# A change to a kernel

A Trainium2 kernel in raw Bass. Each change is traced through the code before it is run; then its result is given, and at the end why.

## The inputs

From the reference program:

~~~python
kernel_name = 'mk_adj_resnorm_d2_adj_r2_4db42d'
_drawn_inputs = setup_inputs
def setup_inputs(seed: int=0):
    np.random.seed(seed)
    _w = jnp.asarray
    def _rec_inputs():
        import jax
        import jax.numpy as jnp
        _gk = jax.random.key(seed)
        x = -0.0002928 + 1 * jax.random.normal(jax.random.fold_in(_gk, 1), (4096, 256), jnp.float32)
        _w = (1.0 + jnp.arange(4096, dtype=jnp.float32)) ** (-0.5)
        _w = _w / _w.mean()
        _pij = jnp.clip(0.00195312 * _w[:, None] * _w[None, :], 0.0, 1.0)
        _a = jax.random.uniform(jax.random.fold_in(_gk, 2), (4096, 4096)) < _pij
        adj = _a.astype(jnp.int32)
        return (x, adj)
    x, adj = _rec_inputs()
    def _L0_gnn_setup():
        import jax, jax.numpy as jnp
        import numpy as np
        EPS = 1e-08
        key = jax.random.key(seed)
        k1, k2, k3 = jax.random.split(key, 3)
        N, IN_DIM, OUT_DIM = (4096, 256, 256)
        h = jax.random.normal(k1, (N, IN_DIM), dtype=jnp.float32)
        adj = jax.random.randint(k2, (N, N), 0, 2, dtype=jnp.int32)
        W = jax.random.normal(k3, (OUT_DIM, IN_DIM), dtype=jnp.float32) * (1.0 / np.sqrt(IN_DIM))
        return {'h': h, 'adj': adj, 'W': W}
    _L0_gnn_all = _L0_gnn_setup()
    _L0_gnn_in = {k: v for k, v in _L0_gnn_all.items() if k in ('W',)}
    del _L0_gnn_all
    def _L1_gnn_setup():
        import jax, jax.numpy as jnp
        import numpy as np
        N, D_IN, D_OUT = (4096, 256, 256)
        key = jax.random.key(seed)
        ks = jax.random.split(key, 8)
        scale_in = 1.0 / np.sqrt(D_IN)
        scale_cat = 1.0 / np.sqrt(2 * D_OUT)
        return {'x': jax.random.normal(ks[0], (N, D_IN), dtype=jnp.float32), 'adj': jax.random.randint(ks[1], (N, N), 0, 2, dtype=jnp.int32), 'W_self': jax.random.uniform(ks[2], (D_IN, D_OUT), jnp.float32, -scale_in, scale_in), 'b_self': jax.random.uniform(ks[3], (D_OUT,), jnp.float32, -scale_in, scale_in), 'W_nb': jax.random.uniform(ks[4], (D_IN, D_OUT), jnp.float32, -scale_in, scale_in), 'b_nb': jax.random.uniform(ks[5], (D_OUT,), jnp.float32, -scale_in, scale_in), 'W_comb': jax.random.uniform(ks[6], (2 * D_OUT, D_OUT), jnp.float32, -scale_cat, scale_cat), 'b_comb': jax.random.uniform(ks[7], (D_OUT,), jnp.float32, -scale_cat, scale_cat)}
    _L1_gnn_all = _L1_gnn_setup()
    _L1_gnn_in = {k: v for k, v in _L1_gnn_all.items() if k in ('W_self', 'b_self', 'W_nb', 'b_nb', 'W_comb', 'b_comb')}
    del _L1_gnn_all
    return {'x': x, 'adj': adj, 'L0_gnn_W': _L0_gnn_in['W'], 'L1_gnn_W_self': _L1_gnn_in['W_self'], 'L1_gnn_b_self': _L1_gnn_in['b_self'], 'L1_gnn_W_nb': _L1_gnn_in['W_nb'], 'L1_gnn_b_nb': _L1_gnn_in['b_nb'], 'L1_gnn_W_comb': _L1_gnn_in['W_comb'], 'L1_gnn_b_comb': _L1_gnn_in['b_comb']}
def setup_inputs(seed=0):
    import zlib
    import numpy as np
    out = dict(_drawn_inputs(seed))
    spreads = {}
    factors = {'L1_gnn_b_self': 6.225, 'L1_gnn_b_nb': 5.271, 'L1_gnn_b_comb': 3.169}
    for name, (base, spread) in spreads.items():
        noise = np.random.default_rng([zlib.crc32(name.encode()), seed]).standard_normal(out[name].shape)
        drawn = base * np.exp(spread * noise) if base else spread * noise
        out[name] = jnp.asarray(drawn.astype(out[name].dtype))
    for name, factor in factors.items():
        out[name] = (out[name] * factor).astype(out[name].dtype)
    return out
~~~

## The kernel

This version passes the check below. Parts that the changes do not touch are left out, as marked.

~~~python
from contextlib import ExitStack
import concourse.bass as bass
from concourse import mybir
F32, F16, F8, I32, U8 = (mybir.dt.float32, mybir.dt.float16, mybir.dt.float8e4, mybir.dt.int32,
                          mybir.dt.uint8)
ALU = mybir.AluOpType
ACT = mybir.ActivationFunctionType
AX = mybir.AxisListType
P = 128
N, D = 4096, 256
KD = D // P
NB = N // P
GB = 4
G = NB // GB
GW = GB * P
# ... lines 16 to 22 left out
AUG = D + 2
# ... lines 24 to 27 left out
FEAT_RANGE = 16384.0
NORM_SCALE = 2048.0
# ... lines 30 to 35 stand in the diff
        engine.wait_ge(semaphore, value)
def wait_apart(engine, semaphore, value, passed):
    wait(engine, semaphore, value)
# ... lines 39 to 43 left out
class Steps:
    def __init__(self, engine, semaphore, base):
        self.engine, self.semaphore, self.base, self.count = engine, semaphore, base, 0
    def step(self, instruction):
        instruction.then_inc(self.semaphore, 1)
        self.count += 1
        return self.base + self.count
    def join(self, value):
# ... lines 52 to 57 stand in the diff
    xT_v = xT.rearrange("(k p) i -> p k i", p=P)
    x_v = x.rearrange("(g q p) d -> g p q d", q=GB, p=P)
    out_v = out.rearrange("(b p) d -> b p d", p=P)
    adjT_v = adjT.rearrange("(c s p) i -> c p s i", s=GB, p=P)
    adj_diag_v = bass.AP(adjT.tensor, 0, [[N + 1, P], [P * (N + 1), NB]])
    ctx = ExitStack()
    with ctx:
        def sb(name, shape, dt):
            return ctx.enter_context(nc.sbuf_tensor(name, shape, dt))
        def sem(name):
            return ctx.enter_context(nc.semaphore(name))
        big = sb("big", [P, G, GB * (AUG + D) // 2], F32)
        big16 = big[:, :, :].bitcast(F16)
        def wh_of(g):
            return partial_of(g)[:, :, 0:D]
# ... lines 73 to 82 left out
        unitT_hi = sb("unitT_hi", [P, KD, N], F16)
        unitT_lo = sb("unitT_lo", [P, KD, N], F16)
        feat = sb("feat", [P, G, GB * (AUG + D)], F16)
        def feat_hi_of(g):
# ... lines 87 to 98 stand in the diff
        prob_lo = sb("prob_lo", [P, GB, GW], F16)
        adj_sb = sb("adj_sb", [P, 4, 2 * GW], I32)
        mask = sb("mask", [P, 4, 2 * GW], F8)
        mgroup = sb("mgroup", [P, 2, NB * GW], F8)
        setup_w = mgroup[:, 0, :].bitcast(F32)
        w_selfT_sb = setup_w[:, 0:KD * D].rearrange("p (k n) -> p k n", k=KD)
        w_nbT_sb = setup_w[:, KD * D:2 * KD * D].rearrange("p (k n) -> p k n", k=KD)
        w_comb_sb = setup_w[:, 2 * KD * D:4 * KD * D].rearrange("p (k n) -> p k n", k=2 * KD)
        early_x1T = mgroup[:, 1, :].bitcast(F16).rearrange("p (g h k i) -> p g h k i", g=EARLY, h=2, k=KD)
# ... lines 108 to 111 left out
        bias_col = sb("bias_col", [P, 2 * KD], F32)
        agg_rows = sb("agg_rows", [P, 2 * D], F32)
        bias_wide = agg_rows[:, :].rearrange("p (k m) -> p k m", k=2 * KD)
        bias_comb = sb("bias_comb", [1, D], F32)
        bias_bc = sb("bias_bc", [P, D], F32)
        ident = sb("ident", [P, P], F32)
        ident16 = sb("ident16", [P, P], F16)
        ones = sb("ones", [P, P], F32)
# ... lines 120 to 122 left out
        mixw = rows
# ... lines 124 to 132 left out
        norm = sb("norm", [P, NB], F32)
        norm_row = sb("norm_row", [NB, P], F32)
        adj_diag = sb("adj_diag", [P, NB], I32)
# ... lines 136 to 144 left out
        extremes = sb("extremes", [P, 2], F32)
        scale_row = sb("scale_row", [1, 4], F32)
        scales = sb("scales", [P, 2], F32)
# ... lines 148 to 154 left out
        deg = sb("deg", [P, GB], F32)
        rdeg = sb("rdeg", [P, GB], F32)
# ... lines 157 to 164 stand in the diff
            return ps[:, 2 + u, 0:width]
        def attn_ps(q, width):
            return ps[:, 4 + q, 0:width]
        def z_ps(slot, half):
            return ps[:, 2 * (1 - slot) + half, :]
        def own_ps(b):
            return ps[:, b % 2, 0:D]
        def agg_ps(q, width):
            return ps[:, 4 + q, 0:width]
# ... lines 174 to 181 left out
        setup_loaded = sem("setup_loaded")
        diag_loaded = sem("diag_loaded")
# ... lines 184 to 188 left out
        wh_copied = sem("wh_copied")
        pool_step = sem("pool_step")
        norm_ready = sem("norm_ready")
# ... lines 192 to 204 stand in the diff
        mix_extremes_ready = sem("mix_extremes_ready")
        mix_extremes_stored = sem("mix_extremes_stored")
        mix_extremes_loaded = sem("mix_extremes_loaded")
        mixw_ready = sem("mixw_ready")
        scale_row_ready = sem("scale_row_ready")
        scales_done = sem("scales_done")
        scales_ready = sem("scales_ready")
# ... lines 212 to 247 left out
        dve_step = sem("dve_step")
# ... lines 249 to 257 left out
        def _(sync):
            def load_xT(g):
                sync.dma_start(xT_sb[:, g % 4], xT_v[:, :, g * GW:(g + 1) * GW]).then_inc(xT_loaded[g % 4], 16)
# ... lines 261 to 265 left out
            def load_direct(a, b, m, slot):
                sync.dma_start(adj_sb[:, slot, :].rearrange("p (s i) -> p s i", s=2),
                               adjT_v[b, :, 2 * m:2 * m + 2, a * GW:(a + 1) * GW]).then_inc(adj_loaded[slot], 16)
            def load_turned(a, b, h, slot):
                sync.dma_start(adj_sb[:, slot, :].rearrange("p (s i) -> p s i", s=GB),
                               adjT_v[a, :, :, bass.ds(b * GW + h * HW, HW)]).then_inc(adj_loaded[slot], 16)
            def load_unit(a, b, m, slot):
                if m % 2 == 0:
                    load_direct(a, b, m // 2, slot)
                else:
                    load_turned(a, b, m // 2, slot)
            def store_direct(a, b, m, slot):
                sync.dma_start(mask_spill[a, :, bass.ds(b * GB + 2 * m, 2), :],
                               mask[:, slot, :].bitcast(U8).rearrange("p (s i) -> p s i", s=2)).then_inc(mask_stored[slot], 16)
# ... lines 280 to 300 stand in the diff
            def load_norms(a):
                sync.dma_start(norm_bc[:, a % 2, :], norm_row_dram[a * GB:(a + 1) * GB, :].rearrange("b p -> (b p)").partition_broadcast(P)).then_inc(norm_bc_loaded, 16)
            load_norms(0)
            def diagonal(a):
                t0, _, u0 = tiles_before(a)
                for m in range(2):
                    slot = (u0 + m) % 4
# ... lines 308 to 312 left out
            def pair(a, b, last):
                t0, u0 = tiles_before(a)[0] + GB, tiles_before(a)[2] + 2
                for m in range(4):
                    slot = (u0 + m) % 4
                    wait_apart(sync, prob_ready, (b - a - 1) * STEP_TILES + (t0 + 2 * m + 2), sync_passed)
                    if not last:
                        load_unit(a, b + 1, m, slot)
                    elif m < 2:
                        load_direct(a + 1, a + 1, m, slot)
                    elif a + 2 < G:
                        load_unit(a + 1, a + 2, m - 2, slot)
                    wait_apart(sync, mask_ready, (b - a - 1) * 4 + (u0 + m + 1), sync_passed)
                    if m % 2 == 0:
                        store_direct(a, b, m // 2, slot)
                    else:
                        store_turned(a, b, m // 2, slot)
            def load_mgroup(ig, slot):
                sync.dma_start(mgroup[:, slot, :].bitcast(U8), mask_spill[ig].rearrange("p b i -> p (b i)")).then_inc(mgroup_loaded[slot], 16)
            def store_x1(a):
                sync.wait_ge(x1_ready, (a + 1) * GB)
                wait(sync, x1h_stored, 16 * 2 * a)
# ... lines 334 to 343 left out
            for a in range(G):
                if a + 1 < G:
# ... lines 346 to 353 stand in the diff
                if a == G - 1:
                    sync.wait_ge(score_done, G * NB)
                    for g in range(EARLY, G - 2):
                        load_x1T(g)
                wait(sync, summed_ready, a * GB)
# ... lines 359 to 371 left out
            for i in range(4):
                sync.wait_ge(mask_stored[i], 16 * (G * NB // 2 // 4))
# ... lines 374 to 388 left out
        def _(pool):
# ... lines 390 to 401 left out
            def norms(g):
# ... lines 403 to 408 left out
                pool.tensor_tensor(norm[:, cols], nsq[:, cols], rnorm[:, cols], ALU.mult).then_inc(pool_step, 1)
                pool.wait_ge(pool_step, g * 3 + 3)
                pool.tensor_tensor(unit_mul[:, cols], rnorm[:, cols], unit_scale[:, :], ALU.mult).then_inc(norm_ready, 1)
# ... lines 412 to 426 left out
        def _(act):
            def squares(g):
                act.wait_ge(wh_copied, g + 1)
                wait(act, nsq_ready, g)
                for b in range(GB):
# ... lines 432 to 445 stand in the diff
            squares(1)
            unit_heads(0)
            def setup_out(n, to, bank, width):
                act.wait_ge(setup_done, n + 1)
                act.wait_ge(nsq_ready, G)
                act.activation(to, ps[:, bank, 0:width], ACT.Copy).then_inc(setup_copied, 1)
            for g in range(1, G):
# ... lines 453 to 463 stand in the diff
                with act.If(eps_matters == 1):
                    wait_apart(act, score_damped, f + 1, act_passed)
                wait_apart(act, score_done, t + 1, act_passed)
                wait(act, prob_ready, t - since + 1)
                act.activation(expo[:, r, first:], score_ps(r)[:, first:], ACT.Exp,
                               scale=1.0 / (UNIT_SCALE * UNIT_SCALE)).then_inc(exp_ready, 1)
            def heads(t, s):
                act.wait_ge(prob_ready, t + 1)
                wait(act, attn_done, t - GB + 1)
                act.activation(prob_hi[:, s, :], prob[:, s, :], ACT.Copy, scale=PROB_SCALE).then_inc(prob_hi_ready, 1)
            def unit_mask(u_slot, s, stored):
                wait_apart(act, mask_stored[u_slot], stored, act_passed)
                act.activation(mask[:, u_slot, :], prob[:, s:s + 2, :].rearrange("p r i -> p (r i)"), ACT.Sign,
                               saturate=False).then_inc(mask_ready, 1)
# ... lines 478 to 488 stand in the diff
                        unit_mask(u % 4, j - 1, 16 * (u // 4))
            def pair(a, b):
                t0, f0, u0 = (first + more for first, more in zip(tiles_before(a), (GB, GB, 2)))
                n = b - a - 1
                tile = lambda j: n * STEP_TILES + (t0 + j)
                act.wait_ge(mirror_done, (a + 1) * (GB - 1))
                exponentials(tile(0), n * GB + f0, 0, GB)
                exponentials(tile(1), n * GB + (f0 + 1), 1, GB)
                for j in range(STEP_TILES):
                    if j == 2:
                        exponentials(tile(4), n * GB + (f0 + 2), 2, GB + 2)
                    heads(tile(j), j % GB)
                    if j == 3:
                        exponentials(tile(5), n * GB + (f0 + 3), 3, GB + 2)
                    if j % 2:
                        m = j // 2
                        unit_mask((u0 + m) % 4, (j - 1) % GB, n * 16 + 16 * ((u0 + m) // 4))
# ... lines 506 to 517 left out
            def value_heads(g):
                for u in range(2):
                    act.wait_ge(z_done, 2 * g + u + 1)
                    act.activation(z_hi_of(g)[:, 2 * u:2 * u + 2, 0:D], z_ps(g % 2, u).rearrange("p (b d) -> p b d", b=2),
                                   ACT.Copy, scale=VALUE_SCALE).then_inc(z_hi_ready, 1)
            def x1_head(a, q):
                act.wait_ge(rows_ready, a * GB + q + 1)
                act.activation(x1_hi_of(a)[:, q, :], x1_of(a)[:, q, :], ACT.Copy, scale=NORM_SCALE).then_inc(x1_hi_ready, 1)
# ... lines 526 to 539 left out
        def _(dve):
            def widen_biases():
                dve.wait_ge(setup_loaded, 16 * 6)
                dve.wait_ge(ones_ready, 2)
                for k in range(2 * KD):
                    ins = dve.tensor_scalar(bias_wide[:, k, :], ones[:, :], bias_col[:, k:k + 1], None, ALU.mult)
                ins.then_inc(bias_wide_ready, 1)
            def copy_wh(g):
                dve.wait_ge(wh_done, g + 1)
                dve.tensor_copy(wh_of(g), ps[:, 2 * (g % 2):2 * (g % 2) + 2, :].rearrange("p a (b d) -> p (a b) d", d=D)).then_inc(wh_copied, 1)
            def unit_tails(g):
# ... lines 551 to 598 stand in the diff
                chain.join(chain.step(dve.tensor_scalar(diag_b[:, :], nsq[:, :], COS_EPS, None, ALU.add)))
                chain.join(chain.step(dve.reciprocal(diag_w[:, :], diag_b[:, :])))
                dve.tensor_tensor(diag_a[:, :], nsq[:, :], diag_w[:, :], ALU.mult).then_inc(diag_arg_ready, 1)
                dve.wait_ge(diag_loaded, 16)
                chain.join(chain.step(dve.tensor_scalar(diag_b[:, :], adj_diag[:, :], 0.0, -PROB_SCALE, ALU.is_gt, ALU.mult)))
                dve.wait_ge(diag_exp_ready, 1)
                chain.join(chain.step(dve.scalar_tensor_tensor(out=diag_w[:, :], in0=diag_b[:, :], scalar=PROB_SCALE,
                                                               in1=diag_e[:, :], op0=ALU.add, op1=ALU.mult)))
# ... lines 607 to 609 left out
            def weight_extreme(e, op):
                dve.wait_ge(setup_copied, 2)
                dve.tensor_reduce(mix_extremes[:, e:e + 1], mixw[:, :, :].rearrange("p k n -> p (k n)"), AX.X, op).then_inc(mix_extremes_ready, 1)
# ... lines 613 to 622 left out
            def split_weights(part):
                ks = slice(part * KD, (part + 1) * KD)
                chain.join(chain.step(dve.tensor_scalar(mixw_hi[:, ks, :], mixw[:, ks, :], mix_scales[:, 0:1], None, ALU.mult)))
                dve.scalar_tensor_tensor(out=mixw_lo[:, ks, :], in0=mixw[:, ks, :], scalar=mix_scales[:, 0:1],
                                         in1=mixw_hi[:, ks, :], op0=ALU.mult, op1=ALU.subtract).then_inc(mixw_ready, 1)
# ... lines 628 to 649 left out
            def mask_diagonal(a, t, f, j, u, u_slot, loaded):
                adj = adj_sb[:, u_slot, (j % 2) * GW:(j % 2 + 1) * GW]
                first = j * P
# ... lines 653 to 656 left out
                ins = dve.scalar_tensor_tensor(out=prob[:, j, first:], in0=adj[:, first:], scalar=0.0,
                                               in1=expo[:, j, first:], op0=ALU.is_gt, op1=ALU.mult)
                if j:
                    dve.wait_ge(mirror_done, a * (GB - 1) + j)
                    ins = dve.scalar_tensor_tensor(out=prob[:, j, 0:first], in0=adj[:, 0:first], scalar=0.0,
# ... lines 662 to 675 left out
            def turned_out(a, b, h, t):
                wait_apart(dve, attn_done, t + 1, dve_passed)
                for u in range(2):
                    to = partial_of(b)[:, 2 * h + u, :]
                    if a == 0:
                        ins = dve.scalar_tensor_tensor(out=to, in0=to, scalar=own_w[:, bass.ds(b * GB + 2 * h + u, 1)],
                                                       in1=turned_ps(u, D + 1), op0=ALU.mult, op1=ALU.add)
                    else:
                        ins = dve.tensor_tensor(to, to, turned_ps(u, D + 1), ALU.add)
                    ins.then_inc(turned_copied, 1)
            def attention_out(a, t):
                dve.wait_ge(attn_done, t + 1)
                for q in range(GB):
                    if a == 0:
                        ins = dve.scalar_tensor_tensor(out=summed[:, q, 0:D + 1], in0=partial_of(0)[:, q, :], scalar=own_w[:, q:q + 1],
                                                       in1=attn_ps(q, D + 1), op0=ALU.mult, op1=ALU.add)
                    else:
                        ins = dve.tensor_tensor(summed[:, q, 0:D + 1], partial_of(a)[:, q, :], attn_ps(q, D + 1), ALU.add)
# ... lines 694 to 707 left out
            def normalised(a, q):
# ... lines 709 to 712 left out
                dve.tensor_scalar(x1_of(a)[:, q, :], summed[:, q, 0:D], meanvar[:, q, 0:1],
                                  rstd[:, q:q + 1], ALU.subtract, ALU.mult).then_inc(rows_ready, 1)
            def split_x1(a, q):
# ... lines 716 to 720 left out
                dve.scalar_tensor_tensor(out=x1_lo_of(a)[:, q, :], in0=x1_of(a)[:, q, :], scalar=NORM_SCALE,
                                         in1=x1_hi_of(a)[:, q, :], op0=ALU.mult, op1=ALU.subtract).then_inc(x1_ready, 1)
# ... lines 723 to 734 left out
            def diagonal(a, between):
                t0, f0, u0 = tiles_before(a)
                for j in range(GB):
                    u = u0 + j // 2
                    if j == GB - 1 and a:
# ... lines 740 to 753 stand in the diff
                if a == 0:
                    split_features(b)
                for j in range(STEP_TILES):
                    u = u0 + j // 2
                    loaded = n * 16 + 16 * (u // 4 + 1)
                    if j == 3 and not first:
                        turned_out(a, b - 1, 1, tile(-1))
                    if j == 7:
                        turned_out(a, b, 0, tile(3))
                    if j in DIRECT:
                        r = DIRECT[j]
                        if j != 4:
                            damping(a, b * GB + r, tile(j), n * GB + (f0 + r), r)
                        mask_direct(tile(j), n * GB + (f0 + r), r, j % GB, n * 4 + u, u % 4, loaded)
                    else:
                        mask_turned(tile(j), j % GB, n * 4 + u, u % 4, loaded)
                    if j:
# ... lines 771 to 776 stand in the diff
                            between.pop(0)()
                tails(tile(STEP_TILES - 1), GB - 1)
            def value_tails(g):
                for u in range(2):
                    dve.wait_ge(z_hi_ready, 2 * g + u + 1)
                    dve.scalar_tensor_tensor(out=z_lo_of(g)[:, 2 * u:2 * u + 2, :], in0=z_ps(g % 2, u).rearrange("p (b d) -> p b d", b=2),
                                             scalar=VALUE_SCALE, in1=z_hi_of(g)[:, 2 * u:2 * u + 2, 0:D],
                                             op0=ALU.mult, op1=ALU.subtract).then_inc(z_ready, 1)
            between = []
            for a in range(G):
                diagonal(a, between)
# ... lines 788 to 798 stand in the diff
                if a < G - 1:
                    pair(a, G - 1, a == G - 2, between)
                for n, piece in enumerate(between):
# ... lines 802 to 806 left out
                between = norm_work(a)
# ... lines 808 to 814 left out
            def own_out(b):
                dve.wait_ge(own_done, b + 1)
                if b < GB:
                    dve.wait_ge(rows_ready, NB)
                else:
                    dve.wait_ge(y_ready, b - GB + 1)
                dve.scalar_tensor_tensor(out=summed[:, b % GB, 0:D], in0=own_ps(b), scalar=mix_scales[:, 2:3],
                                         in1=bias_bc[:, :], op0=ALU.mult, op1=ALU.add).then_inc(own_ready, 1)
            def block_out(b):
# ... lines 824 to 826 left out
                dve.tensor_scalar(deg[:, q:q + 1], agg_ps(q, D + 1)[:, D:D + 1], ones[:, 0:1], mix_scales[:, 3:4],
                                  ALU.max, ALU.mult).then_inc(deg_step, 1)
# ... lines 829 to 839 left out
            def finish(b):
                q = b % GB
                dve.wait_ge(rstd_ready, NB + b + 1)
                wait(dve, y_stored[q], b // GB * 16)
                dve.tensor_scalar(rows[:, q, :], summed[:, q, 0:D], meanvar[:, q, 0:1], rstd[:, q:q + 1],
                                  ALU.subtract, ALU.mult).then_inc(y_ready, 1)
            dve.wait_ge(setup_copied, 3)
# ... lines 847 to 855 left out
        def _(pe):
            def project(g):
                if g:
                    pe.wait_ge(xT_loaded[g % 4], 16 * (g // 4 + (1 if g % 4 else 0)))
                wait(pe, wh_copied, g - 1)
                for b in range(GB):
                    if g == 0:
                        pe.wait_ge(x0_loaded[b], 16)
                    for k in range(KD):
# ... lines 865 to 888 stand in the diff
                tgt = slice(a * GW + first, (a + 1) * GW)
                to = score_ps(j)[:, first:]
                for k in range(KD):
                    pe.matmul(to, unitT_hi[:, k, src], unitT_lo[:, k, tgt], start=(k == 0), stop=False)
                    pe.matmul(to, unitT_hi[:, k, src], unitT_hi[:, k, tgt], start=False, stop=False)
                    ins = pe.matmul(to, unitT_lo[:, k, src], unitT_hi[:, k, tgt], start=False, stop=(k == KD - 1))
                ins.then_inc(score_done, 1)
            def mirror(a, j):
                if j:
                    pe.wait_ge(exp_ready, tiles_before(a)[1] + j + 1)
# ... lines 899 to 936 stand in the diff
                wait(pe, prob_ready, t - 1)
                for s in range(2):
                    for u in range(2):
                        ins = pe.transpose(score_ps(j)[:, (2 * s + u) * P:(2 * s + u + 1) * P],
                                           expo[:, 2 * h + u, (2 * qp + s) * P:(2 * qp + s + 1) * P], ident[:, :])
                ins.then_inc(score_done, 1)
            def add_up(acc, s, cols, g, r, start, stop):
                pe.matmul(acc(D + 1), prob_hi[:, s, cols], feat_hi_of(g)[:, r, 0:D + 1], start=start, stop=False)
                pe.matmul(acc(D), prob_hi[:, s, cols], feat_lo_of(g)[:, r, :], start=False, stop=False)
                return pe.matmul(acc(D + 1), prob_lo[:, s, cols], feat_hi_of(g)[:, r, 0:D + 1], start=False, stop=stop)
            def attend_direct(a, g, r, t, s, start, stop):
                pe.wait_ge(prob_lo_ready, t + 1)
                for q in range(GB):
                    if start:
                        wait(pe, attn_copied, (a - 1) * GB + q + 1)
                    ins = add_up(lambda w: attn_ps(q, w), s, slice(q * P, (q + 1) * P), g, r, start, stop)
                ins.then_inc(attn_done, 1)
            def attend_turned(a, t, s, qp, copied):
                pe.wait_ge(prob_lo_ready, t + 1)
                if qp == 0:
                    wait(pe, turned_copied, copied)
                for r in range(2):
                    for u in range(2):
                        ins = add_up(lambda w: turned_ps(u, w), s, slice((2 * r + u) * P, (2 * r + u + 1) * P),
                                     a, 2 * qp + r, qp == 0 and r == 0, qp == 1 and r == 1)
                ins.then_inc(attn_done, 1)
            def front(a, b, j):
# ... lines 964 to 971 left out
                if j in DIRECT:
                    direct_scores(a, b * GB + DIRECT[j], t, j)
# ... lines 974 to 976 left out
            def ahead(a, b, j, last):
                size = GB if b is None else STEP_TILES
                if j + AHEAD < size:
                    front(a, b, j + AHEAD)
# ... lines 981 to 986 stand in the diff
                    front(a, b + 1, j + AHEAD - size)
                else:
                    front(a + 1, None, j + AHEAD - size)
            def diagonal(a):
# ... lines 991 to 996 left out
            def pair(a, b, last):
                t0 = tiles_before(a)[0] + GB
                halves = 2 * sum(G - 1 - k for k in range(a))
                n = b - a - 1
                if a == 0:
# ... lines 1002 to 1007 stand in the diff
                    if j in DIRECT:
                        attend_direct(a, b, DIRECT[j], t, j % GB, False, last and j == 5)
                    else:
                        h, qp = TURNED[j]
                        attend_turned(a, t, j % GB, qp, n * 4 + 2 * (halves + h))
            front(0, None, 2)
# ... lines 1014 to 1022 stand in the diff
            pe.wait_ge(prob_ready, G * NB)
            pe.wait_ge(turned_copied, G * (G - 1) * 2)
            pe.wait_ge(mixw_ready, 2)
            def combined(to, hi, lo, part, done):
                for k in range(KD):
                    pe.matmul(to, hi[:, k], mixw_hi[:, part * KD + k, :], start=(k == 0), stop=False)
                    pe.matmul(to, hi[:, k], mixw_lo[:, part * KD + k, :], start=False, stop=False)
                    ins = pe.matmul(to, lo[:, k], mixw_hi[:, part * KD + k, :], start=False, stop=(k == KD - 1))
                if done is not None:
                    ins.then_inc(done, 1)
            def values(g):
# ... lines 1034 to 1039 left out
                wait(pe, z_ready, 2 * (g - 1))
# ... lines 1041 to 1044 left out
            def own(b):
                g, cols = b // GB, slice(b % GB * P, (b % GB + 1) * P)
                pe.wait_ge(x1T_loaded[g], 16 * 2)
                wait(pe, own_ready, b - 1)
                combined(own_ps(b), x1T_of(g, 0)[:, :, cols], x1T_of(g, 1)[:, :, cols], 0, own_done)
            def add_neighbours(b, sources):
                q, slot = b % GB, b // GB % 2
                for g in sources:
                    for r in range(GB):
# ... lines 1054 to 1056 left out
                        ins = pe.matmul(agg_ps(q, D), lhsT, z_lo_of(g)[:, r, :], start=False, stop=(jb == NB - 1))
# ... lines 1058 to 1118 left out
~~~

## The check

Each version is built for the chip and then run in the instruction-level simulator with its race detector on. The run must end, and the outputs must be finite and agree with the reference within bounds. A version can fail by a data race, a semaphore race, a deadlock, NaN or inf, wrong values, a read of memory that it has not written, or a refusal by the build. The simulator fills memory that was never written with NaN and refuses most reads of bytes that still belong to an earlier tile.

## Change 1, to the kernel above

~~~diff
--- before.py
+++ after.py
@@ -30,6 +30,8 @@
 VALUE_RANGE = 128.0
 VALUE_SCALE = 1.0 / (VALUE_RANGE * NORM_SCALE)
 EARLY = 4
+UNIT_SLOTS = 4
+PROMPT = 6
 EPS_MATTERS_BELOW = 0.5
 def wait(engine, semaphore, value):
     if not (isinstance(value, int) and value <= 0):
@@ -52,6 +54,7 @@
         self.engine.wait_ge(self.semaphore, value)
 def gnn_program(nc, xT, x, adjT, w0T, w_selfT, b_self, w_nbT, b_nb, w_comb, b_comb, out):
     mask_spill = nc.dram_tensor("mask_spill", [G, P, NB, GW], U8, kind="Internal").ap()
+    unit_dram = nc.dram_tensor("unit_dram", [G, 2, GW, D], F16, kind="Internal").ap()
     x1h_dram = nc.dram_tensor("x1h_dram", [2, G, GW, D], F16, kind="Internal").ap()
     mix_extremes_dram = nc.dram_tensor("mix_extremes_dram", [P, 2], F32, kind="Internal").ap()
     norm_row_dram = nc.dram_tensor("norm_row_dram", [NB, P], F32, kind="Internal").ap()
@@ -87,12 +90,13 @@
             return feat[:, g, 0:GB * AUG].rearrange("p (b d) -> p b d", d=AUG)
         def feat_lo_of(g):
             return feat[:, g, GB * AUG:GB * (AUG + D)].rearrange("p (b d) -> p b d", d=D)
+        def unit_of(g):
+            return feat[:, G // 2 + g % UNIT_SLOTS, 0:2 * GB * D].rearrange("p (h b d) -> p h b d", h=2, b=GB)
         def x1_of(g):
             return feat[:, g, 0:2 * GB * D].bitcast(F32).rearrange("p (b d) -> p b d", d=D)
         work = sb("work", [P, 8 * GW], F32)
         xT_sb = feat[:, :, :].bitcast(F32).rearrange("p g d -> p (g d)")[:, 0:4 * KD * GW].rearrange(
             "p (r k i) -> p r k i", r=4, k=KD)
-        unit = work[:, 4 * GW:8 * GW].bitcast(F16).rearrange("p (r h b d) -> p r h b d", r=2, h=2, b=GB)
         expo = work[:, 0:4 * GW].rearrange("p (r i) -> p r i", r=GB)
         prob = work[:, 4 * GW:8 * GW].rearrange("p (r i) -> p r i", r=GB)
         prob_hi = sb("prob_hi", [P, GB, GW], F16)
@@ -157,8 +161,8 @@
         ps = ctx.enter_context(nc.psum_tensor("ps", [P, 8, GW], F32))
         def wh_ps(slot, b):
             return ps[:, 2 * slot + b // 2, (b % 2) * D:(b % 2 + 1) * D]
-        def unitT_ps(slot, half):
-            return ps[:, 4 + 2 * half + slot, :].bitcast(F16).rearrange("p (k i) -> p k i", k=KD)
+        def unitT_ps(half):
+            return ps[:, 4 + 2 * half, :].bitcast(F16).rearrange("p (k i) -> p k i", k=KD)
         def score_ps(tile):
             return ps[:, tile % 2, :]
         def turned_ps(u, width):
@@ -192,13 +196,15 @@
         unit_hi_ready = sem("unit_hi_ready")
         unit_ready = sem("unit_ready")
         unitT_done = sem("unitT_done")
-        unitT_hi_ready = sem("unitT_hi_ready")
-        unitT_lo_ready = sem("unitT_lo_ready")
+        unitT_ready = sem("unitT_ready")
+        unit_stored = [sem(f"unit_stored{g}") for g in range(G)]
+        unitT_loaded = [sem(f"unitT_loaded{g}") for g in range(G)]
         bias_wide_ready = sem("bias_wide_ready")
         setup_done = sem("setup_done")
         setup_copied = sem("setup_copied")
         extremes_ready = sem("extremes_ready")
         extremes_turned = sem("extremes_turned")
+        norms_turned = sem("norms_turned")
         norms_copied = sem("norms_copied")
         norm_row_stored = sem("norm_row_stored")
         norm_bc_loaded = sem("norm_bc_loaded")
@@ -280,21 +286,37 @@
             def store_turned(a, b, h, slot):
                 sync.dma_start(mask_spill[b, :, a * GB:(a + 1) * GB, h * HW:(h + 1) * HW],
                                mask[:, slot, :].bitcast(U8).rearrange("p (s i) -> p s i", s=GB)).then_inc(mask_stored[slot], 16)
-            load_direct(0, 0, 0, 0)
-            load_direct(0, 0, 1, 1)
-            sync.dma_start(w_selfT_sb, w_selfT.rearrange("(k p) n -> p k n", p=P)).then_inc(setup_loaded, 16)
-            sync.dma_start(w_nbT_sb, w_nbT.rearrange("(k p) n -> p k n", p=P)).then_inc(setup_loaded, 16)
-            sync.dma_start(w_comb_sb, w_comb.rearrange("(k p) n -> p k n", p=P)).then_inc(setup_loaded, 16)
-            with nc.allow_non_contiguous_dma(reason="biases as columns, the diagonal: single elements"):
-                sync.dma_start(bias_col[:, 0:KD], b_self.rearrange("(k p) -> p k", p=P)).then_inc(setup_loaded, 16)
-                sync.dma_start(bias_col[:, KD:2 * KD], b_nb.rearrange("(k p) -> p k", p=P)).then_inc(setup_loaded, 16)
-                sync.dma_start(bias_comb[:, :], b_comb.rearrange("(a n) -> a n", a=1)).then_inc(setup_loaded, 16)
-                sync.dma_start(adj_diag[:, :], adj_diag_v).then_inc(diag_loaded, 16)
+            def load_setup():
+                sync.dma_start(w_selfT_sb, w_selfT.rearrange("(k p) n -> p k n", p=P)).then_inc(setup_loaded, 16)
+                sync.dma_start(w_nbT_sb, w_nbT.rearrange("(k p) n -> p k n", p=P)).then_inc(setup_loaded, 16)
+                sync.dma_start(w_comb_sb, w_comb.rearrange("(k p) n -> p k n", p=P)).then_inc(setup_loaded, 16)
+                with nc.allow_non_contiguous_dma(reason="biases as columns, the diagonal: single elements"):
+                    sync.dma_start(bias_col[:, 0:KD], b_self.rearrange("(k p) -> p k", p=P)).then_inc(setup_loaded, 16)
+                    sync.dma_start(bias_col[:, KD:2 * KD], b_nb.rearrange("(k p) -> p k", p=P)).then_inc(setup_loaded, 16)
+                    sync.dma_start(bias_comb[:, :], b_comb.rearrange("(a n) -> a n", a=1)).then_inc(setup_loaded, 16)
+                    sync.dma_start(adj_diag[:, :], adj_diag_v).then_inc(diag_loaded, 16)
+            def store_units(g):
+                sync.wait_ge(unit_ready, g + 1)
+                sync.dma_start(unit_dram[g].rearrange("h (b p) d -> p h b d", p=P), unit_of(g)).then_inc(unit_stored[g], 16)
+            def load_unitT(g):
+                sync.wait_ge(unit_stored[g], 16)
+                for half, to in enumerate((unitT_hi, unitT_lo)):
+                    sync.dma_start_transpose(to[:, :, g * GW:(g + 1) * GW], unit_dram[g, half]).then_inc(unitT_loaded[g], 16)
             for g in range(4, G):
                 sync.wait_ge(wh_done, g - 3)
                 load_xT(g)
+                if g == 4:
+                    load_setup()
+                if g == 5:
+                    load_direct(0, 0, 0, 0)
+                    load_direct(0, 0, 1, 1)
+            for g in range(1, PROMPT):
+                store_units(g)
+                if g > 1:
+                    load_unitT(g - 1)
             load_unit(0, 1, 0, 2)
             load_unit(0, 1, 1, 3)
+            load_unitT(PROMPT - 1)
             sync.wait_ge(norms_copied, 1)
             sync.dma_start(norm_row_dram[:, :], norm_row[:, :]).then_inc(norm_row_stored, 16)
             sync.wait_ge(norm_row_stored, 16)
@@ -346,8 +368,16 @@
                     wait(sync, prob_ready, tiles_before(a)[0])
                     load_norms(a + 1)
                 diagonal(a)
+                if a == 0:
+                    pair(0, 1, False)
+                    store_units(PROMPT)
+                    pair(0, 2, False)
+                    store_units(PROMPT + 1)
+                    load_unitT(PROMPT)
+                    pair(0, 3, False)
+                    load_unitT(PROMPT + 1)
                 if a < G - 2:
-                    with sync.Fori(a + 1, G - 1) as b:
+                    with sync.Fori(a + 1 if a else 4, G - 1) as b:
                         pair(a, b, False)
                 if a < G - 1:
                     pair(a, G - 1, True)
@@ -432,14 +462,14 @@
                     ins = act.activation(rows[:, b, :], wh_of(g)[:, b, :], ACT.Square,
                                          accum_out=nsq[:, g * GB + b:g * GB + b + 1])
                 ins.then_inc(nsq_ready, 1)
-            def unitT_out(g):
-                act.wait_ge(unitT_done, g + 1)
-                act.activation(unitT_hi[:, :, g * GW:(g + 1) * GW], unitT_ps(g % 2, 0), ACT.Copy).then_inc(unitT_hi_ready, 1)
             def unit_heads(g):
                 act.wait_ge(norm_ready, g + 1)
-                wait(act, unitT_done, g - 1)
+                if g == UNIT_SLOTS:
+                    act.wait_ge(unitT_done, 1)
+                if g > UNIT_SLOTS:
+                    act.wait_ge(unit_stored[g - UNIT_SLOTS], 16)
                 for b in range(GB):
-                    ins = act.activation(unit[:, g % 2, 0, b, :], wh_of(g)[:, b, :], ACT.Copy,
+                    ins = act.activation(unit_of(g)[:, 0, b, :], wh_of(g)[:, b, :], ACT.Copy,
                                          scale=unit_mul[:, g * GB + b:g * GB + b + 1])
                 ins.then_inc(unit_hi_ready, 1)
             squares(0)
@@ -453,11 +483,6 @@
                 if g + 1 < G:
                     squares(g + 1)
                 unit_heads(g)
-                if g == G - 2:
-                    setup_out(0, mixw[:, 0:KD, :].rearrange("p k n -> p (k n)"), 3, KD * D)
-                if g == G - 1:
-                    setup_out(1, mixw[:, KD:2 * KD, :].rearrange("p k n -> p (k n)"), 1, KD * D)
-                unitT_out(g - 1)
             act.wait_ge(flag_ready, 1)
             eps_matters = act.value_load(eps_flag[0:1, 0:1], min_val=0, max_val=1)
             def exponentials(t, f, r, since, first=0):
@@ -478,11 +503,12 @@
             def diagonal(a):
                 t0, f0, u0 = tiles_before(a)
                 exponentials(t0, f0, 0, STEP_TILES)
-                if a == 0:
-                    unitT_out(G - 1)
                 for j in range(GB):
                     if j + 1 < GB:
                         exponentials(t0 + j + 1, f0 + j + 1, j + 1, STEP_TILES if j == 0 else STEP_TILES - 2, (j + 1) * P)
+                    if a == 0 and j == 0:
+                        setup_out(0, mixw[:, 0:KD, :].rearrange("p k n -> p (k n)"), 5, KD * D)
+                        setup_out(1, mixw[:, KD:2 * KD, :].rearrange("p k n -> p (k n)"), 7, KD * D)
                     heads(t0 + j, j)
                     if j % 2:
                         u = u0 + j // 2
@@ -551,48 +577,45 @@
                 dve.wait_ge(unit_hi_ready, g + 1)
                 dve.wait_ge(wh_copied, g + 1)
                 for b in range(GB):
-                    ins = dve.scalar_tensor_tensor(out=unit[:, g % 2, 1, b, :], in0=wh_of(g)[:, b, :],
+                    ins = dve.scalar_tensor_tensor(out=unit_of(g)[:, 1, b, :], in0=wh_of(g)[:, b, :],
                                                    scalar=unit_mul[:, g * GB + b:g * GB + b + 1],
-                                                   in1=unit[:, g % 2, 0, b, :], op0=ALU.mult, op1=ALU.subtract)
+                                                   in1=unit_of(g)[:, 0, b, :], op0=ALU.mult, op1=ALU.subtract)
                 ins.then_inc(unit_ready, 1)
-            def unitT_out(g):
-                dve.wait_ge(unitT_done, g + 1)
-                dve.tensor_copy(unitT_lo[:, :, g * GW:(g + 1) * GW], unitT_ps(g % 2, 1)).then_inc(unitT_lo_ready, 1)
+            def unitT_out():
+                dve.wait_ge(unitT_done, 1)
+                dve.tensor_copy(unitT_hi[:, :, 0:GW], unitT_ps(0)).then_inc(unitT_ready, 1)
+                dve.tensor_copy(unitT_lo[:, :, 0:GW], unitT_ps(1)).then_inc(unitT_ready, 1)
             chain = Steps(dve, dve_step, 0)
             copy_wh(0)
             copy_wh(1)
             for g in range(G):
                 if g + 2 < G:
                     copy_wh(g + 2)
-                if g < G - 1:
+                if g < PROMPT:
                     unit_tails(g)
+                if g == 1:
+                    unitT_out()
                 if g == 2:
                     widen_biases()
-                if 0 < g < G - 1:
-                    unitT_out(g - 1)
             dve.wait_ge(norm_ready, G)
             dve.reduce_max(extremes[:, 0:1], norm[:, :], AX.X)
             dve.tensor_reduce(extremes[:, 1:2], norm[:, :], AX.X, ALU.min).then_inc(extremes_ready, 1)
-            for g in range(G):
-                dve.memset(feat_hi_of(g)[:, :, D:D + 1], 1.0)
             dve.wait_ge(extremes_turned, 1)
-            chain.join(chain.step(dve.reduce_max(scale_row[0:1, 2:3], ps[0:1, 2, 0:P], AX.X)))
+            chain.join(chain.step(dve.reduce_max(scale_row[0:1, 2:3], ps[0:1, 4, 0:P], AX.X)))
             chain.join(chain.step(dve.tensor_scalar(scale_row[0:1, 1:2], scale_row[0:1, 2:3], 1e-30, 1.0 / FEAT_RANGE, ALU.max, ALU.mult)))
             dve.reciprocal(scale_row[0:1, 0:1], scale_row[0:1, 1:2]).then_inc(scale_row_ready, 1)
-            chain.join(chain.step(dve.tensor_reduce(scale_row[0:1, 3:4], ps[0:1, 2, P:2 * P], AX.X, ALU.min)))
+            chain.join(chain.step(dve.tensor_reduce(scale_row[0:1, 3:4], ps[0:1, 4, P:2 * P], AX.X, ALU.min)))
             dve.tensor_scalar(eps_flag[0:1, :], scale_row[0:1, 3:4], EPS_MATTERS_BELOW, None, ALU.is_lt).then_inc(flag_ready, 1)
-            dve.tensor_copy(norm_row[:, :], ps[0:NB, 2, 2 * P:3 * P]).then_inc(norms_copied, 1)
             dve.wait_ge(scales_done, 1)
-            dve.tensor_copy(scales[:, :], ps[:, 2, 3 * P:3 * P + 2]).then_inc(scales_ready, 1)
-            unit_tails(G - 1)
+            dve.tensor_copy(scales[:, :], ps[:, 4, 3 * P:3 * P + 2]).then_inc(scales_ready, 1)
             dve.wait_ge(scales_ready, 1)
             def split_features(g):
+                dve.memset(feat_hi_of(g)[:, :, D:D + 1], 1.0)
                 dve.tensor_scalar(feat_hi_of(g)[:, :, 0:D], wh_of(g), scales[:, 0:1], None, ALU.mult).then_inc(feat_hi_step, 1)
                 dve.wait_ge(feat_hi_step, g + 1)
                 dve.scalar_tensor_tensor(out=feat_lo_of(g), in0=wh_of(g), scalar=scales[:, 0:1],
                                          in1=feat_hi_of(g)[:, :, 0:D], op0=ALU.mult, op1=ALU.subtract).then_inc(feat_ready, 1)
             split_features(0)
-            unitT_out(G - 2)
             dve.wait_ge(flag_ready, 1)
             eps_matters = dve.value_load(eps_flag[0:1, 0:1], min_val=0, max_val=1)
             def diagonal_weights():
@@ -740,14 +763,15 @@
                         turned_out(a - 1, G - 1, 1, t0 - 1)
                     damping(a, a * GB + j, t0 + j, f0 + j, j, j * P)
                     mask_diagonal(a, t0 + j, f0 + j, j, u, u % 4, 16 * (u // 4 + 1))
-                    if a == 0 and j == 0:
-                        unitT_out(G - 1)
                     if j:
                         tails(t0 + j - 1, j - 1)
+                    if a == 0 and j == 1:
+                        dve.wait_ge(norms_turned, 1)
+                        dve.tensor_copy(norm_row[:, :], ps[0:NB, 2, 0:P]).then_inc(norms_copied, 1)
                     if between and 0 < a < G - 1 and j < GB - 1:
                         between.pop(0)()
                 tails(t0 + GB - 1, GB - 1)
-            def pair(a, b, first, between):
+            def pair(a, b, first, between, late=None):
                 t0, f0, u0 = (before + more for before, more in zip(tiles_before(a), (GB, GB, 2)))
                 n = b - a - 1
                 tile = lambda j: n * STEP_TILES + (t0 + j)
@@ -771,6 +795,8 @@
                         tails(tile(j - 1), (j - 1) % GB)
                     if j == 2:
                         damping(a, b * GB + 2, tile(4), n * GB + (f0 + 2), 2)
+                    if late is not None and j == 5:
+                        unit_tails(late)
                     if between and j != 3:
                         between.pop(0)()
                         if a == G - 2:
@@ -788,11 +814,13 @@
                 if a == 0:
                     diagonal_weights()
                     between = [lambda: weight_extreme(0, ALU.max), lambda: weight_extreme(1, ALU.min)]
-                unrolled = list(range(a + 1, G - 1))[:2 if a else 1]
+                unrolled = list(range(a + 1, G - 1))[:2]
                 for b in unrolled:
-                    pair(a, b, b == a + 1, between)
+                    pair(a, b, b == a + 1, between, PROMPT + b - 1 if a == 0 else None)
                 if a == 0:
                     between = [weight_scales, lambda: split_weights(0), lambda: split_weights(1)]
+                    for g in range(1, G):
+                        dve.wait_ge(unit_stored[g], 16)
                 if a + 1 + len(unrolled) < G - 1:
                     with dve.Fori(a + 1 + len(unrolled), G - 1) as b:
                         pair(a, b, False, None)
@@ -865,24 +893,20 @@
                         ins = pe.matmul(wh_ps(g % 2, b), xT_sb[:, g % 4, k, b * P:(b + 1) * P], w0T_sb[:, k, :],
                                         start=(k == 0), stop=(k == KD - 1))
                 ins.then_inc(wh_done, 1)
-            def turn_units(g):
-                pe.wait_ge(unit_ready, g + 1)
-                wait(pe, unitT_hi_ready, g - 1)
-                wait(pe, unitT_lo_ready, g - 1)
+            def turn_units():
+                pe.wait_ge(unit_ready, 1)
                 for half in range(2):
                     for b in range(GB):
                         for k in range(KD):
-                            ins = pe.transpose(unitT_ps(g % 2, half)[:, k, b * P:(b + 1) * P],
-                                               unit[:, g % 2, half, b, k * P:(k + 1) * P], ident16[:, :])
+                            ins = pe.transpose(unitT_ps(half)[:, k, b * P:(b + 1) * P],
+                                               unit_of(0)[:, half, b, k * P:(k + 1) * P], ident16[:, :])
                 ins.then_inc(unitT_done, 1)
             pe.wait_ge(w0_loaded, 16)
             pe.wait_ge(consts_ready, 2)
-            for g in range(4):
+            for g in range(G):
                 project(g)
-            for g in range(G - 4):
-                turn_units(g)
-                project(g + 4)
-            turn_units(G - 4)
+                if g == 3:
+                    turn_units()
             def direct_scores(a, jb, t, j, first=0):
                 wait(pe, prob_ready, t - 1)
                 src = bass.ds(jb * P, P)
@@ -899,38 +923,31 @@
                     for r in range(j):
                         ins = pe.transpose(score_ps(j)[:, r * P:(r + 1) * P], expo[:, r, j * P:(j + 1) * P], ident[:, :])
                     ins.then_inc(mirror_done, 1)
-            pe.wait_ge(wh_copied, G)
-            pe.wait_ge(unitT_hi_ready, 1)
-            pe.wait_ge(unitT_lo_ready, 1)
-            direct_scores(0, 0, 0, 0)
             def combine(part, w, bank):
                 for h in range(KD):
                     for k in range(KD):
                         ins = pe.matmul(ps[:, bank, h * D:(h + 1) * D], w[:, k, h * P:(h + 1) * P],
                                         w_comb_sb[:, part * KD + k, :], start=(k == 0), stop=(k == KD - 1))
                 ins.then_inc(setup_done, 1)
+            pe.wait_ge(unitT_ready, 2)
+            pe.wait_ge(wh_copied, G - 1)
+            direct_scores(0, 0, 0, 0)
             pe.wait_ge(setup_loaded, 16 * 6)
-            combine(0, w_selfT_sb, 3)
-            turn_units(G - 3)
-            combine(1, w_nbT_sb, 1)
-            turn_units(G - 2)
+            combine(0, w_selfT_sb, 5)
+            combine(1, w_nbT_sb, 7)
             pe.wait_ge(extremes_ready, 1)
-            pe.transpose(ps[0:1, 2, 0:P], extremes[:, 0:1], ident[:, :])
-            pe.transpose(ps[0:1, 2, P:2 * P], extremes[:, 1:2], ident[:, :])
-            pe.transpose(ps[0:NB, 2, 2 * P:3 * P], norm[:, :], ident[:, :]).then_inc(extremes_turned, 1)
+            pe.transpose(ps[0:1, 4, 0:P], extremes[:, 0:1], ident[:, :])
+            pe.transpose(ps[0:1, 4, P:2 * P], extremes[:, 1:2], ident[:, :]).then_inc(extremes_turned, 1)
+            direct_scores(0, 1, 1, 1, P)
+            pe.wait_ge(wh_copied, G)
+            pe.transpose(ps[0:NB, 2, 0:P], norm[:, :], ident[:, :]).then_inc(norms_turned, 1)
             pe.wait_ge(scale_row_ready, 1)
-            pe.wait_ge(norms_copied, 1)
-            pe.matmul(ps[:, 2, 3 * P:3 * P + 2], ones[0:1, :], scale_row[0:1, 0:2], start=True, stop=True).then_inc(scales_done, 1)
-            pe.wait_ge(setup_copied, 2)
-            direct_scores(0, 1, 1, 1, P)
-            turn_units(G - 1)
+            pe.matmul(ps[:, 4, 3 * P:3 * P + 2], ones[0:1, :], scale_row[0:1, 0:2], start=True, stop=True).then_inc(scales_done, 1)
             pe.wait_ge(bias_wide_ready, 1)
-            pe.wait_ge(setup_copied, 1)
             for k in range(2 * KD):
                 pe.matmul(ps[:, 3, 0:D], bias_wide[:, k, :], w_comb_sb[:, k, :], start=(k == 0), stop=False)
             pe.matmul(ps[:, 3, 0:D], ones[0:1, :], bias_comb[0:1, :], start=False, stop=True).then_inc(setup_done, 1)
-            pe.wait_ge(unitT_hi_ready, G)
-            pe.wait_ge(unitT_lo_ready, G)
+            pe.wait_ge(setup_copied, 2)
             pe.wait_ge(scales_ready, 1)
             def turned_scores(t, j, h, qp, f):
                 pe.wait_ge(exp_ready, f + 1)
@@ -981,6 +998,8 @@
                 elif b is None:
                     if j + AHEAD == size:
                         mirror(a, GB - 1)
+                        if a == 0:
+                            pe.wait_ge(unitT_loaded[1], 32)
                     if a + 1 < G:
                         front(a, a + 1, j + AHEAD - size)
                 elif not last:
@@ -1002,6 +1021,7 @@
                     pe.wait_ge(feat_ready, b + 1)
                     if isinstance(b, int) and b == 1:
                         pe.wait_ge(setup_copied, 3)
+                        pe.wait_ge(norms_copied, 1)
                 for j in range(STEP_TILES):
                     ahead(a, b, j, last)
                     t = n * STEP_TILES + (t0 + j)
@@ -1014,9 +1034,17 @@
             for a in range(G):
                 diagonal(a)
                 if a == 0:
-                    pair(0, 1, False)
-                if a < G - 2:
-                    with pe.Fori(max(a + 1, 2), G - 1) as b:
+                    for b, needed in ((1, (2,)), (2, (3, 4, 5)), (5, (6, 7))):
+                        for g in needed:
+                            pe.wait_ge(unitT_loaded[g], 32)
+                        if b == 2:
+                            with pe.Fori(2, 5) as b:
+                                pair(0, b, False)
+                        else:
+                            pair(0, b, False)
+                    pair(0, 6, False)
+                elif a < G - 2:
+                    with pe.Fori(a + 1, G - 1) as b:
                         pair(a, b, False)
                 if a < G - 1:
                     pair(a, G - 1, True)
~~~

### Trace

1. Hunks in order, with G = 8, GB = 4, GW = 512.
   - Constants `UNIT_SLOTS = 4`, `PROMPT = 6`; DRAM `unit_dram`.
   - `unit_of(g)` moves the unit rows from `work` to feat slots 4 to 7.
   - `unitT_ps(half)` keeps banks 4 and 6 only.
   - Semaphores `unitT_ready`, `unit_stored[g]`, `unitT_loaded[g]`, `norms_turned`.
   - sync: setup loads are delayed; unit stores and transposing loads are added, groups 6 and 7 inside the pairs of a = 0.
   - ACT: new slot waits in `unit_heads`; `setup_out` moves to banks 5 and 7 in `diagonal(0)`.
   - DVE: only group 0 is copied from PSUM; extremes and scales move to bank 4; the norm copy moves to `diagonal(0)`; the ones memset goes into `split_features`; late tails.
   - PE: only group 0 is turned; combine uses banks 5 and 7; extremes and scales use bank 4, norms bank 2; several waits go.

2. Does `unit_of` overlap `xT_sb`? A feat slot is 4·(258+256) = 2056 halves, 4112 bytes. `xT_sb` covers 4·2·512·4 = 16384 bytes; slot 4 starts at 16448. Disjoint. A unit takes 4096 of the 4112 bytes.

3. Slot reuse in `unit_heads`. Group 4 returns to slot 4 after `act.wait_ge(unitT_done, 1)`, PE's last read of unit 0. Group 5 waits `unit_stored[1]`, group 7 waits `unit_stored[3]`, each 16 from a single DMA. DVE writes the low half after `unit_hi_ready`, hence behind the same waits.

4. Features over units. `split_features(4)` first writes slot 4 in the DVE loop that starts at b = 3. Before it stands `dve.wait_ge(unit_stored[g], 16)` for g = 1 to 7, so every store has read its rows. Slots 0 to 2 lie under `xT_sb` only, and DVE has seen `wh_done` 8 in `copy_wh(7)`. The memset of column D precedes the incremented writes on the same DVE queue, and PE waits `feat_ready`.

5. Can those waits hang? `unit_stored[7]` needs sync through `pair(0, 2)`, which needs `mask_ready` for that pair's last unit. ACT needs `prob_ready` of tile 7 and `attn_done` of tile 3; PE reaches them with `feat_ready` 3, given at the start of DVE's `pair(0, 2)`. `unit_ready` 8 comes at j = 5 of that DVE pair. Nothing there needs DVE's pair 3. Earlier, `unit_heads(7)` needs store 3, which needs only `unit_ready` 4. This part is free of a cycle.

6. PE's reads of unitT. Group 0 is covered by `unitT_ready` 2. The front of pair 1 comes after `unitT_loaded[1]` reaches 32, both transposes. Pair 1 waits for group 2, pairs 2 to 4 wait for groups 3, 4, 5, and pair 5 for 6 and 7, so the looked-ahead group is always included. All transposes come from sync, one stream; the Trainium skill's warning about two transposing streams does not apply to these. The dtype is F16, the destination SBUF.

7. Banks after the projections. Groups 6 and 7 use banks 0, 1 and 2, 3. `direct_scores(0, 0, 0, 0)` and tile 1 write banks 0 and 1 after `wh_copied` 7, groups 0 to 6. Bank 2 (norms) and bank 3 (bias) come after `wh_copied` 8. Banks 4 and 6 are reused after `unitT_ready` 2. Banks 5 and 7 are released by `setup_copied` 2 before attention. Bank 2 is guarded by `norms_copied` at PE's pair 1.

8. Bank 4 during the scale exchange. PE transposes the extremes to columns 0:128 and 128:256 and increments `extremes_turned`. DVE then runs:
   `reduce_max(scale_row[0:1, 2:3], ps[0:1, 4, 0:P])`, a tensor_scalar, `reciprocal(...).then_inc(scale_row_ready, 1)`, and only afterwards `tensor_reduce(scale_row[0:1, 3:4], ps[0:1, 4, P:2 * P], AX.X, ALU.min)`.
   PE goes on with tile 1, `wh_copied` 8, the norm transpose, then `pe.wait_ge(scale_row_ready, 1)` and `pe.matmul(ps[:, 4, 3 * P:3 * P + 2], ...)`.

9. Question: what orders DVE's min read of bank 4 before PE's scale matmul into bank 4? The removed PE code had `pe.wait_ge(norms_copied, 1)` between the wait for `scale_row_ready` and the matmul, and DVE gave `norms_copied` after the min reduction. That wait has moved to PE's `pair(0, 1)`, and the increment to `diagonal(0)`, j = 1. The remaining PE waits before the matmul are `extremes_ready`, `wh_copied` 8 and `scale_row_ready` 1; all three are given before the min reduction. Its own `dve_step` increment is waited for only by DVE. `flag_ready` follows it, but no printed PE line waits for it.

10. Do disjoint columns save it? The read takes partition 0, columns 128 to 255; the write takes columns 384 and 385 on all 128 partitions. Both touch bank 4, quadrant 0. The Trainium skill's PSUM page states that a TensorE write and a VectorE read on the same bank and quadrant collide even at disjoint columns, that hardware does not arbitrate, and that semaphores must guard by bank. The two are unordered: `scale_row_ready` releases the matmul exactly as DVE moves on to the reduction. Within DVE the reduction may follow closely, but no edge reaches PE. This is a PSUM bank conflict.

11. Does `scale_row` also race? The matmul reads elements 0:2; DVE writes element 3. Disjoint SBUF bytes, closed.

12. Remaining: sync needs `norms_copied` before `load_norms(0)`, and DVE now gives it only at j = 1, after `damping` for j = 0 and 1. Whether `damping` waits for `norm_bc_loaded` outside its conditional lies in lines left out, so no hang can be claimed. PE's `setup_copied` 2 needs ACT's first two exponentials, whose scores PE issued earlier; no cycle on the printed lines.

13. Late tails: `unit_tails(6)` at j = 5 of pair 1 and `unit_tails(7)` in pair 2 read `wh_of(6)` and `wh_of(7)`, while `turned_out` has altered only partials 1 and 2 by then. Closed.

14. Weighing: buffer moves, transposed loads and pair order hold on the printed lines. The certain missing edge is PE's scale matmul against DVE's minimum reduction in bank 4, met in setup before attention starts. The forecast is a data race of the PSUM bank kind; the unseen damping wait is the lesser risk.

Verdict before the run: it fails with a data race (chance of passing: 14 in 100).

### Result

The version failed with a data race.

~~~text
PsumBankConflict: PSUM bank conflict (core 0): PE WRITE(ps) and the earlier DVE READ(ps) both use PSUM bank 4, partitions 0-31, and nothing orders them: the earlier instruction is DVE instruction #44 and engine PE is only synchronized with DVE instructions through #43.
Prior Instruction I-2994 : DVE TensorReduce out=[dt.float32@scale_row_set+3:[[4, 1], [1, 1]]] in=[dt.float32@ps_set+2176:[[4096, 1], [1, 128]]] op=AluOpType.min axis=AxisListType.X  update:S[dve_step]++1
Current Instruction I-8245 :  PE Matmult wait:S[scale_row_ready]>=1 out=[dt.float32@ps_set+2432:[[4096, 128], [1, 2]]] in=[dt.float32@scale_row_set:[[4, 1], [1, 2]], dt.float32@ones_set:[[128, 1], [1, 128]]] start_tensor_calc=True stop_tensor_calc=True tile_size=(32, 128) tile_position=(0, 0)  update:S[scales_done]++1
~~~

## Trying a fix

Step 9 found it, and step 10 named the bank: DVE #44 in the message is the minimum `tensor_reduce`, while the matmul's `scale_row_ready` covers DVE only through #43, the `reciprocal`. A repair must put the reduction before that increment; swapping two DVE lines needs no extra wait.

~~~diff
--- before.py
+++ after.py
@@ -604,6 +604,6 @@
             chain.join(chain.step(dve.reduce_max(scale_row[0:1, 2:3], ps[0:1, 4, 0:P], AX.X)))
             chain.join(chain.step(dve.tensor_scalar(scale_row[0:1, 1:2], scale_row[0:1, 2:3], 1e-30, 1.0 / FEAT_RANGE, ALU.max, ALU.mult)))
+            chain.join(chain.step(dve.tensor_reduce(scale_row[0:1, 3:4], ps[0:1, 4, P:2 * P], AX.X, ALU.min)))
             dve.reciprocal(scale_row[0:1, 0:1], scale_row[0:1, 1:2]).then_inc(scale_row_ready, 1)
-            chain.join(chain.step(dve.tensor_reduce(scale_row[0:1, 3:4], ps[0:1, 4, P:2 * P], AX.X, ALU.min)))
             dve.tensor_scalar(eps_flag[0:1, :], scale_row[0:1, 3:4], EPS_MATTERS_BELOW, None, ALU.is_lt).then_inc(flag_ready, 1)
             dve.wait_ge(scales_done, 1)
~~~

The reduction is joined through `dve_step` before the reciprocal is issued, so `scale_row_ready` now tells PE that both bank 4 reads ended. The number of `dve_step` increments and their order stay the same, and the reduction needs only `extremes_turned`, so no cycle arises. The remaining risk is a fault hidden behind the first: `norms_copied` given after two `damping` calls, whose waits are left out, or an ordering in the late stores and transposed loads. Chance of passing: 77 in 100.

The patched version passed the check.

The run confirms that giving `scale_row_ready` after the joined minimum reduction removes the reported conflict, and that no other fault shows in this check; the patched version was not run on a chip. The patch cures the fault. The reciprocal now waits for that reduction. A PE wait for `flag_ready` before the matmul would supply the same edge, so the sentence above that a repair must put the reduction before the `scale_row_ready` increment is too strict.

## Why change 1 failed

The rule is the one step 10 takes from the Trainium skill's PSUM page: a TensorE write and a VectorE read of one bank and quadrant need an order even at disjoint columns.

Before the change the two also shared a bank, bank 2. There `pe.wait_ge(norms_copied, 1)` stood before the matmul, and DVE gave `norms_copied` after the reduction.

By that page, if the accesses overlap in time on a chip, it raises a PSUM_COLLISION error and the read mostly returns wrong data. Not run.

The trace in hindsight. The forecast was right. Steps 9 and 10 decided it: the `norms_copied` wait that moved away, then bank 4 and quadrant 0 shared despite disjoint columns. Step 9's list of PE's remaining waits is not full: `unitT_ready` 2, `wh_copied` 7 and `setup_loaded` also stand before the matmul. None of them follows the reduction, so its conclusion holds.

Step 5 says store 3 "needs only `unit_ready` 4". Sync must first pass `wh_done` 1 to 4, `unit_ready` 2 and 3, and `unit_stored[1]` in `load_unitT(1)`. Its conclusion holds.

Step 13 says "only partials 1 and 2 by then". At j = 5 of pair 1 no partial is altered; at j = 5 of pair 2 only partial 1 is, since partial 2 changes at j = 7. Its conclusion holds.

Step 12 rested on the left-out `damping` lines. The patched version keeps that order and passed, so the doubt is settled for the checked inputs only; the other value of the flag is not known to have been run.

To carry over. When a change moves a wait away from a TensorE write into a PSUM bank, list every VectorE or ScalarE access, read or write, to that bank and quadrant, disjoint columns included, and check that each is still ordered before or after the TensorE write. A wait on an earlier step of the same chain does not order a later read.
